# A change to a kernel

A Trainium2 kernel in raw Bass. Each change is traced through the code before it is run; then its result is given, and at the end why.

## The inputs

From the reference program:

~~~python
kernel_name = 'mk_macaron_d1_jaxref_r8_4f74c4'
~~~

The reference program's inputs, by name, type and shape:

~~~text
L0_attn_x: float32 [32, 256, 128]
L0_attn_gamma: float32 [128]
L0_attn_W_qkv: float32 [128, 3072]
L0_attn_W_gates: float32 [128, 16]
L0_attn_b_gates: float32 [16]
L0_attn_W_out: float32 [1024, 128]
L0_ffn_W_r: float32 [128, 128]
L0_ffn_W_k: float32 [128, 128]
L0_ffn_W_v: float32 [128, 128]
L0_ffn_mu_r: float32 [128]
L0_ffn_mu_k: float32 [128]
~~~

## The kernel

This version passes the check below.

~~~python
import numpy as np
import concourse.bass as bass
from concourse import mybir
from contextlib import ExitStack
TOKENS, DIM, HEADS, HEAD_DIM = 8192, 128, 16, 64
SEQ, WINDOW = 256, 32
GROUP = 512
GROUPS = TOKENS // GROUP
TILES = GROUP // 128
QUADS = TILES
FIRST, LAST = -3, GROUPS + 1
LOOP_FROM, LOOPS = 2, 5
HQ = HEADS * WINDOW
EPS = 1e-5
NEG = -1e30
C_IDENT, C_EYE, C_MASK, C_BLOCK, C_SEL, C_KEYS, C_END = 0, 128, 160, 416, 544, 560, 688
WORK = [(0, "F"), (0, "out"), (0, "v1"), (0, "k2"),
        (1, "F"), (1, "out"), (1, "r2"), (1, "v2"),
        (2, "F"), (2, "out"), (2, "zT"), (2, "G"), (2, "T1"),
        (3, "F"), (3, "out"), (3, "T2"), (3, "k1"), (3, "r1")]
WORK_BANK = {use: 6 + i % 2 for i, use in enumerate(WORK)}
def constants():
    p = np.arange(128)
    c = np.zeros((128, C_END), np.float32)
    c[:, C_IDENT:C_IDENT + 128] = np.eye(128)
    c[:, C_EYE:C_EYE + 32] = (p[:, None] % 32) == np.arange(32)[None]
    query, key, own = p[:, None] % 32, p[None] % 32, p[:, None] < 32
    seen = np.where(own, key <= query, key >= query)
    c[:, C_MASK:C_MASK + 128] = np.where(seen, 0.0, NEG)
    c[:, C_MASK + 128:C_MASK + 256] = np.where(seen & (own | (p[None] >= 32)), 0.0, NEG)
    c[:, C_BLOCK:C_BLOCK + 128] = (p[:, None] // 32) == (p[None] // 32)
    c[:, C_SEL:C_SEL + HEADS] = (p[:, None] % HEADS) == np.arange(HEADS)[None]
    j, q = p[:, None] % 32, np.arange(32)[None]
    after = p[:, None] >= 32
    for k, half in enumerate((j <= q, j >= q, j <= q, (j >= q) & after)):
        c[:, C_KEYS + 32 * k:C_KEYS + 32 * k + 32] = np.where(half, 0.0, NEG)
    return c
def macaron(nc, x_in, gamma, w_qkv, w_gates, b_gates, w_out, w_r, w_k, w_v, mu_r, mu_k, consts, out):
    dt = mybir.dt
    f32, f32r, bf16, f16, i32 = dt.float32, dt.float32r, dt.bfloat16, dt.float16, dt.int32
    ALU, ACT, AX = mybir.AluOpType, mybir.ActivationFunctionType, mybir.AxisListType
    x_tiles = x_in.rearrange("b (n p) c -> p (b n) c", p=128)
    out_tiles = out.rearrange("b (n p) c -> p (b n) c", p=128)
    ctx = ExitStack()
    with ctx:
        def sb(name, shape, dtype=f32):
            return ctx.enter_context(nc.sbuf_tensor(name, shape, dtype))
        def sem(name):
            return ctx.enter_context(nc.semaphore(name))
        cst = sb("cst", [128, C_END])
        ident = cst[:, C_IDENT:C_IDENT + 128]
        keys_seen = cst[:, C_KEYS:C_KEYS + 128].rearrange("p (f i q) -> p f i q", f=2, i=2)
        sel = cst[:, C_SEL:C_SEL + HEADS].unsqueeze(2).to_broadcast([128, HEADS, WINDOW])
        eye_bf = sb("eye_bf", [128, 32], bf16)
        mask_bf = sb("mask_bf", [128, 2, 128], bf16)
        blocks_r = sb("blocks_r", [128, 128], f32r)
        gam = sb("gam", [128, 1])
        mu = sb("mu", [128, 2])
        gate_bias = sb("gate_bias", [128, HEADS])
        wg = sb("wg", [128, HEADS])
        fold_qk = [sb(n, [128, HEADS, 128], f32r) for n in ("fold_qk_hi", "fold_qk_lo")]
        fold_vo = sb("fold_vo", [128, HEADS, 128])
        ffn_wT = sb("ffn_wT", [128, 3, 128])
        x = sb("x", [128, TOKENS // 128, DIM])
        t = [sb(f"t{i}", [128, HEADS, GROUP]) for i in range(2)]
        zT = [sb(f"zT{i}", [128, WINDOW + GROUP]) for i in range(2)]
        z_own = [sb(f"z_own{i}", [128, TILES, 2, DIM], f16) for i in range(2)]
        z_prev = [sb(f"z_prev{i}", [128, TILES, 2, DIM], f16) for i in range(2)]
        zT_hi = sb("zT_hi", [128, GROUP], f32r)
        zT_lo = sb("zT_lo", [128, GROUP], f32r)
        z = sb("z", [128, TILES, DIM])
        z_parts = sb("z_parts", [128, TILES, 2, DIM], f16)
        gate = [sb(f"gate{i}", [128, TILES, HEADS]) for i in range(2)]
        U = sb("U", [128, HEADS, 4, WINDOW])
        P = [sb(f"P{i}", [128, 2, HQ]) for i in range(2)]
        P_hi = sb("P_hi", [128, 2, HQ], f16)
        P_lo = sb("P_lo", [128, 2, HQ], f16)
        shift_rows = sb("shift_rows", [128, HQ], f32r)
        factor_rows = sb("factor_rows", [128, HQ], f32r)
        m_half = sb("m_half", [128, 2 * HEADS])
        m_full = sb("m_full", [128, HEADS])
        m_parts = sb("m_parts", [128, 2 * HEADS], f32r)
        m_turned = sb("m_turned", [128, 32])
        d_half = sb("d_half", [128, 2 * HEADS])
        den = sb("den", [128, HEADS])
        f_full = sb("f_full", [128, HEADS])
        f_parts = sb("f_parts", [128, 2 * HEADS], f32r)
        f_turned = sb("f_turned", [128, 32])
        stats = sb("stats", [128, 3 * TILES, 6])
        mean_var = sb("mean_var", [128, 3 * TILES, 2])
        ra, rt, nscale, nbias = (sb(n, [128, 3 * TILES]) for n in ("ra", "rt", "nscale", "nbias"))
        pause = sb("pause", [128, 4])
        act_pause = sb("act_pause", [128, 3])
        pool_pause = sb("pool_pause", [128, 1])
        y = [sb(f"y{i}", [128, TILES, DIM]) for i in range(2)]
        yT = [sb(f"yT{i}", [128, 2, SEQ + 1]) for i in range(2)]
        xr = [sb(f"xr{i}", [128, GROUP]) for i in range(2)]
        xk = [sb(f"xk{i}", [128, GROUP]) for i in range(2)]
        kact = [sb(f"kact{i}", [128, GROUP]) for i in range(2)]
        tanh_r = [sb(f"tanh_r{i}", [128, GROUP]) for i in range(2)]
        stage = t[1][:, :, :].rearrange("p h n -> p (h n)")
        wqkv_st = stage[:, 0:3072]
        wT_st = stage[:, 3072:6144].rearrange("p (j c) -> p j c", c=128)
        wout_st = stage[:, 6144:7168].rearrange("p (j c) -> p j c", c=128)
        ffn_st = stage[:, 7168:7552].rearrange("p (j c) -> p j c", c=128)
        ps = ctx.enter_context(nc.psum_tensor("ps", [128, 8, 512], f32))
        S = ps[:, 0:2, :]
        def prod(i):
            return ps[:, 2 + i, :]
        def work(q, kind):
            return ps[:, WORK_BANK[q, kind], :]
        s_const, s_ffn_weights, s_weights, s_load0, s_load1, s_loadrest = (
            sem(n) for n in ("s_const", "s_ffn_weights", "s_weights", "s_load0", "s_load1", "s_loadrest"))
        s_pad, s_scaled, s_tr, s_trc = (sem(n) for n in ("s_pad", "s_scaled", "s_tr", "s_trc"))
        s_fold, s_foldhi, s_foldlo, s_foldvo = (sem(n) for n in ("s_fold", "s_foldhi", "s_foldlo", "s_foldvo"))
        s_scores, s_shiftrows, s_shift, s_exp, s_mask = (
            sem(n) for n in ("s_scores", "s_shiftrows", "s_shift", "s_exp", "s_mask"))
        s_frows, s_factor, s_pn, s_phi, s_plo = (sem(n) for n in ("s_frows", "s_factor", "s_pn", "s_phi", "s_plo"))
        s_u, s_uev, s_t, s_tev, s_out, s_outadd = (sem(n) for n in ("s_u", "s_uev", "s_t", "s_tev", "s_out", "s_outadd"))
        s_z, s_zTp, s_zT, s_zsplit, s_zhi, s_zlo, s_zk = (
            sem(n) for n in ("s_z", "s_zTp", "s_zT", "s_zsplit", "s_zhi", "s_zlo", "s_zk"))
        s_gp, s_g, s_gexp, s_stat = (sem(n) for n in ("s_gp", "s_g", "s_gexp", "s_stat"))
        s_y, s_yTp, s_yT, s_diff, s_mix, s_kp, s_relu, s_kact, s_rp, s_th, s_vp, s_gv, s_x = (
            [sem(f"{n}{i + 1}") for i in range(2)]
            for n in ("s_y", "s_yTp", "s_yT", "s_diff", "s_mix", "s_kp", "s_relu", "s_kact", "s_rp", "s_th", "s_vp",
                      "s_gv", "s_x"))
        s_link, s_store = sem("s_link"), sem("s_store")
        def group(s):
            return 0 <= s < GROUPS
        def scored(s, q):
            return 0 <= QUADS * s + q + 1 < QUADS * GROUPS
        def projected(s, q):
            return 0 <= QUADS * s + q - 1 < QUADS * GROUPS
        def heads_of(s, q):
            ahead = 2 if q == 3 else 1
            return (ahead, [4 * ((q + 1) % 4) + j for j in range(4)]) if group(s + ahead) else (ahead, [])
        def loop_slots(engine, slot):
            for s in range(FIRST, LOOP_FROM):
                slot(s, s)
            with engine.Fori(0, LOOPS) as it:
                for k in range(2):
                    slot(it * 2 + (LOOP_FROM + k), LOOP_FROM + k)
            for s in range(LOOP_FROM + 2 * LOOPS, LAST + 1):
                slot(s, s)
        def fold_heads(dst, odd, hb):
            return dst[:, 8 * hb + odd:8 * hb + odd + 7:2, :]
        def fold_bank(bank):
            return ps[:, bank, :].rearrange("p (j c) -> p j c", c=128)
        block = ctx.enter_context(nc.Block())
        @block.sync
        def _(sp):
            sp.dma_start(x[:, 0:TILES, :], x_tiles[:, 0:TILES, :]).then_inc(s_load0, 16)
            sp.dma_start(ffn_st[:, 0, :], w_r).then_inc(s_ffn_weights, 16)
            sp.dma_start(ffn_st[:, 1, :], w_k).then_inc(s_ffn_weights, 16)
            sp.dma_start(ffn_st[:, 2, :], w_v).then_inc(s_ffn_weights, 16)
            sp.dma_start(cst[:, :], consts).then_inc(s_const, 16)
            sp.dma_start(wqkv_st, w_qkv).then_inc(s_weights, 16)
            sp.dma_start(x[:, TILES:2 * TILES, :], x_tiles[:, TILES:2 * TILES, :]).then_inc(s_load1, 16)
            sp.dma_start(wout_st, w_out.rearrange("(j p) c -> p j c", p=128)).then_inc(s_weights, 16)
            sp.dma_start(x[:, 2 * TILES:, :], x_tiles[:, 2 * TILES:, :]).then_inc(s_loadrest, 16)
            def slot(g, s):
                cur = s % 2
                if group(s - 2):
                    sp.wait_ge(s_x[1], g - 1)
                    rows = bass.ds(TILES * (g - 2), TILES)
                    sp.dma_start(out_tiles[:, rows, :], x[:, rows, :]).then_inc(s_store, 16)
                if group(s + 2):
                    sp.wait_ge(s_zlo, g + 3)
                    if group(s):
                        sp.wait_ge(s_u, QUADS * g + QUADS)
                    sp.dma_start(z_own[cur][:, :, :, :], z_parts[:, :, :, :]).then_inc(s_zk, 16)
                    sp.dma_start(z_prev[cur][32:128, :, :, :], z_parts[0:96, :, :, :]).then_inc(s_zk, 16)
                    sp.dma_start(z_prev[cur][0:32, 1:TILES, :, :], z_parts[96:128, 0:TILES - 1, :, :]).then_inc(s_zk, 16)
            loop_slots(sp, slot)
            sp.wait_ge(s_store, 16 * GROUPS)
        @block.tensor
        def _(pe):
            mm = pe.matmul
            holder = {}
            def take(bank):
                if holder.get(bank) is not None:
                    pe.wait_ge(*holder[bank])
            pe.wait_ge(s_const, 16)
            pe.wait_ge(s_ffn_weights, 16 * 5)
            for j in range(3):
                i = pe.transpose(ps[:, 7, 128 * j:128 * j + 128], ffn_st[:, j, :], ident)
            i.then_inc(s_tr, 1)
            holder[7] = (s_trc, 1)
            def transpose_weights():
                pe.wait_ge(s_scaled, 1)
                for b in range(6):
                    for j in range(4):
                        c = 128 * (4 * b + j)
                        i = pe.transpose(ps[:, b, 128 * j:128 * j + 128], wqkv_st[:, c:c + 128], ident)
                    i.then_inc(s_tr, 1)
            def fold_weights():
                def fold(bank, j, odd, a, b):
                    rows = slice(64 * odd, 64 * odd + 64)
                    c = 128 * (j % 4)
                    return mm(ps[:, bank, c:c + 128], a(j)[rows, :], b(j)[rows, :], start=True, stop=True)
                def wq(j):
                    return wT_st[:, j, :]
                def wk(j):
                    return wT_st[:, 8 + j, :]
                def wv(j):
                    return wT_st[:, 16 + j, :]
                def wo(j):
                    return wout_st[:, j, :]
                pe.wait_ge(s_trc, 7)
                for j in range(8):
                    for odd in range(2):
                        i = fold(2 * odd + j // 4, j, odd, wq, wk)
                i.then_inc(s_fold, 1)
                for j in range(4):
                    for odd in range(2):
                        i = fold(4 + odd, j, odd, wv, wo)
                i.then_inc(s_fold, 1)
                pe.wait_ge(s_foldhi, 1)
                pe.wait_ge(s_foldlo, 1)
                for j in range(4, 8):
                    for odd in range(2):
                        i = fold(odd, j, odd, wv, wo)
                i.then_inc(s_fold, 1)
                pe.wait_ge(s_foldvo, 2)
            def slot(g, s):
                cur, nxt = s % 2, (s + 1) % 2
                if s >= LOOP_FROM and group(s + 2):
                    for i in range(4):
                        holder[2 + i] = (s_uev, 16 * g - 3 + i)
                    holder[6], holder[7] = (s_relu[0], g + 3), (s_th[0], g + 3)
                def turn(q, kind, src, done, value, made, freed):
                    pe.wait_ge(made, value)
                    bank = work(q, kind)
                    take(WORK_BANK[q, kind])
                    for i in range(TILES):
                        op = pe.transpose(bank[:, 128 * i:128 * i + 128], src[:, i, :], ident)
                    op.then_inc(done, 1)
                    holder[WORK_BANK[q, kind]] = (freed, value)
                def ffn_k(q, kind, layer, gg):
                    pe.wait_ge(s_mix[layer], gg + 1)
                    take(WORK_BANK[q, kind])
                    mm(work(q, kind), ffn_wT[:, 1, :], xk[layer][:, :], start=True, stop=True).then_inc(s_kp[layer], 1)
                    holder[WORK_BANK[q, kind]] = (s_relu[layer], gg + 1)
                def by_tile(q, kind, src, weights, done):
                    take(WORK_BANK[q, kind])
                    for i in range(TILES):
                        c = slice(128 * i, 128 * i + 128)
                        op = mm(work(q, kind)[:, c], src[:, c], weights, start=True, stop=True)
                    op.then_inc(done, 1)
                def ffn_r(q, kind, layer, gg):
                    by_tile(q, kind, xr[layer], ffn_wT[:, 0, :], s_rp[layer])
                    holder[WORK_BANK[q, kind]] = (s_th[layer], gg + 1)
                def ffn_v(q, kind, layer, gg):
                    pe.wait_ge(s_kact[layer], gg + 1)
                    by_tile(q, kind, kact[layer], ffn_wT[:, 2, :], s_vp[layer])
                    holder[WORK_BANK[q, kind]] = (s_gv[layer], gg + 1)
                def gates(q):
                    pe.wait_ge(s_zT, g + 3)
                    take(WORK_BANK[q, "G"])
                    for i in range(TILES):
                        tokens = zT[cur][:, WINDOW + 128 * i:WINDOW + 128 * i + 128]
                        op = mm(work(q, "G")[:, 16 * i:16 * i + 16], tokens, wg[:, :], start=True, stop=True)
                    op.then_inc(s_gp, 1)
                    holder[WORK_BANK[q, "G"]] = (s_g, g + 3)
                def units(q, late):
                    if q == 0 and not late and group(s + 2):
                        ffn_v(0, "v1", 0, g + 2)
                    if q == 0 and late and group(s - 2):
                        ffn_k(0, "k2", 1, g - 2)
                    if q == 1 and not late and group(s - 2):
                        ffn_r(1, "r2", 1, g - 2)
                    if q == 1 and late and group(s - 2):
                        ffn_v(1, "v2", 1, g - 2)
                    if q == 2 and not late and group(s + 2):
                        turn(2, "zT", z, s_zTp, g + 3, s_z, s_zT)
                    if q == 2 and late and group(s + 2):
                        gates(2)
                    if q == 2 and late and group(s + 3):
                        turn(2, "T1", y[0], s_yTp[0], g + 4, s_y[0], s_yT[0])
                    if q == 3 and not late and group(s - 1):
                        turn(3, "T2", y[1], s_yTp[1], g, s_y[1], s_yT[1])
                    if q == 3 and not late and group(s + 3):
                        ffn_k(3, "k1", 0, g + 3)
                    if q == 3 and late and group(s + 3):
                        ffn_r(3, "r1", 0, g + 3)
                def scores(q):
                    nq = (q + 1) % 4
                    own = cur if q < 3 else nxt
                    quad = QUADS * g + q + 1
                    if (s, q) == (-1, 3):
                        for i in range(2):
                            rows = slice(32 * i, 32 * i + 32)
                            every_head = eye_bf[rows, :].unsqueeze(1).to_broadcast([32, HEADS, 32])
                            mm(S[:, i, :], mask_bf[rows, int(nq % 2 == 0), :], every_head, start=True, stop=False,
                               skip_group_check=True)
                    else:
                        pe.wait_ge(s_mask, quad)
                    if q == 3:
                        pe.wait_ge(s_tev, HEADS * (g + 2))
                    for i in range(2):
                        for j in range(4):
                            b = 4 * nq + j
                            keys = 32 * (b + 1 - i)
                            op = mm(S[32 * j:32 * j + 32, i, :], zT[own][:, keys:keys + 32],
                                    t[own][:, :, 32 * b:32 * b + 32], start=False, stop=True, skip_group_check=True)
                        op.then_inc(s_scores, 1)
                def folded_queries(q):
                    ahead, heads = heads_of(s, q)
                    if heads and q == 3:
                        pe.wait_ge(s_zsplit, g + ahead + 1)
                    for j, h in enumerate(heads):
                        take(2 + j)
                        mm(prod(j), fold_qk[1][:, h, :], zT_hi[:, :], start=True, stop=False)
                        mm(prod(j), fold_qk[0][:, h, :], zT_lo[:, :], start=False, stop=False)
                        mm(prod(j), fold_qk[0][:, h, :], zT_hi[:, :], start=False, stop=True).then_inc(s_t, 1)
                        holder[2 + j] = (s_tev, HEADS * (g + ahead) + h + 1)
                def products(q):
                    quad = QUADS * g + q
                    if q == 0:
                        pe.wait_ge(s_zk, 48 * (g + 1))
                    pe.wait_ge(s_phi, quad + 1)
                    for b in range(4):
                        take(2 + b)
                    sides = (z_own[cur], z_prev[cur])
                    for low in range(2):
                        for i in range(2):
                            for b in range(4):
                                r = slice(32 * b, 32 * b + 32)
                                mm(prod(b), sides[i][r, q, low, :], P_hi[r, i, :], start=(low == 0 and i == 0),
                                   stop=False)
                    pe.wait_ge(s_plo, quad + 1)
                    for i in range(2):
                        for b in range(4):
                            r = slice(32 * b, 32 * b + 32)
                            op = mm(prod(b), sides[i][r, q, 0, :], P_lo[r, i, :], start=False, stop=(i == 1))
                    op.then_inc(s_u, 1)
                    for b in range(4):
                        holder[2 + b] = (s_uev, 4 * quad + b + 1)
                for q in range(QUADS):
                    quad = QUADS * g + q
                    if scored(s, q):
                        scores(q)
                    if group(s):
                        pe.wait_ge(s_frows, quad + 1)
                        take(WORK_BANK[q, "F"])
                        mm(work(q, "F"), blocks_r[:, :], factor_rows[:, :], start=True, stop=True).then_inc(s_factor, 1)
                        holder[WORK_BANK[q, "F"]] = (s_pn, quad + 1)
                    if projected(s, q):
                        pe.wait_ge(s_uev, 4 * quad)
                        take(WORK_BANK[q, "out"])
                        for h in range(HEADS):
                            op = mm(work(q, "out")[:, 0:128], U[:, h, :, :].rearrange("p b q -> p (b q)"),
                                    fold_vo[:, h, :], start=(h == 0), stop=(h == HEADS - 1))
                        op.then_inc(s_out, 1)
                        holder[WORK_BANK[q, "out"]] = (s_outadd, quad)
                    if scored(s, q):
                        pe.wait_ge(s_shiftrows, quad + 2)
                        for i in range(2):
                            mm(S[:, i, :], blocks_r[:, :], shift_rows[:, :], start=False, stop=True,
                               skip_group_check=True).then_inc(s_shift, 1)
                    folded_queries(q)
                    units(q, False)
                    if group(s):
                        products(q)
                    units(q, True)
                    if (s, q) == (-3, 3):
                        transpose_weights()
                    if (s, q) == (-2, 0):
                        fold_weights()
            loop_slots(pe, slot)
        @block.scalar
        def _(act):
            act.dma_start(mu[:, 0:1], mu_r.rearrange("(p a) -> p a", a=1)).then_inc(s_ffn_weights, 16)
            act.dma_start(mu[:, 1:2], mu_k.rearrange("(p a) -> p a", a=1)).then_inc(s_ffn_weights, 16)
            act.dma_start(gam[:, :], gamma.rearrange("(p a) -> p a", a=1)).then_inc(s_weights, 16)
            act.dma_start(wg[:, :], w_gates).then_inc(s_weights, 16)
            act.dma_start(gate_bias[:, :], b_gates.rearrange("(a h) -> a h", a=1).to_broadcast([128, HEADS])
                          ).then_inc(s_weights, 16)
            act.wait_ge(s_tr, 1)
            act.activation(ffn_wT[:, 0:2, :], ps[:, 7, 0:256].rearrange("p (j c) -> p j c", c=128), ACT.Copy)
            act.activation(ffn_wT[:, 2, :], ps[:, 7, 256:384], ACT.Copy, scale=0.25).then_inc(s_trc, 1)
            act.wait_ge(s_pad, 1)
            def copy_transposes():
                for b in range(6):
                    act.wait_ge(s_tr, b + 2)
                    act.activation(wT_st[:, 4 * b:4 * b + 4, :], fold_bank(b), ACT.Copy,
                                   scale=HEAD_DIM ** -0.5 if b < 2 else 1.0).then_inc(s_trc, 1)
            def copy_folded():
                act.wait_ge(s_fold, 1)
                for odd in range(2):
                    for hb in range(2):
                        op = act.activation(fold_heads(fold_qk[0], odd, hb), fold_bank(2 * odd + hb), ACT.Copy)
                op.then_inc(s_foldhi, 1)
                for hb in range(2):
                    act.wait_ge(s_fold, 2 + hb)
                    for odd in range(2):
                        op = act.activation(fold_heads(fold_vo, odd, hb), fold_bank(odd + (4 if hb == 0 else 0)),
                                            ACT.Copy)
                    op.then_inc(s_foldvo, 1)
            def slot(g, s):
                cur, nxt = s % 2, (s + 1) % 2
                def normalise(which, dst, gg, done):
                    act.wait_ge(s_stat, g + 1 - FIRST)
                    act.activation(act_pause[:, which:which + 1], cst[:, 0:1], ACT.Copy)
                    for i in range(TILES):
                        c = TILES * which + i
                        rows = x[:, bass.ds(TILES * gg + i, 1), :]
                        op = act.activation(dst[:, i:i + 1, :], rows, ACT.Identity, scale=nscale[:, c:c + 1],
                                            bias=nbias[:, c:c + 1])
                    op.then_inc(done, 1)
                def turned(q, kind, layer, gg):
                    act.wait_ge(s_yTp[layer], gg + 1)
                    act.activation(yT[layer][:, :, 1:], work(q, kind).rearrange("p (b n) -> p b n", b=2),
                                   ACT.Copy).then_inc(s_yT[layer], 1)
                def relu(q, kind, layer, gg):
                    act.wait_ge(s_kp[layer], gg + 1)
                    act.activation(kact[layer][:, :], work(q, kind), ACT.Relu).then_inc(s_relu[layer], 1)
                def tanh(q, kind, layer, gg, first):
                    if not first:
                        act.wait_ge(s_x[layer], gg)
                    act.wait_ge(s_rp[layer], gg + 1)
                    act.activation(tanh_r[layer][:, :], work(q, kind), ACT.Tanh, scale=0.5).then_inc(s_th[layer], 1)
                for q in range(QUADS):
                    quad = QUADS * g + q
                    if q == 2 and group(s + 2):
                        normalise(2, z, g + 2, s_z)
                    if q == 2 and group(s + 3):
                        normalise(0, y[0], g + 3, s_y[0])
                    if q == 3 and group(s - 1):
                        normalise(1, y[1], g - 1, s_y[1])
                    if group(s):
                        act.wait_ge(s_pn, quad + 1)
                        act.activation(P_hi[:, :, :], P[q % 2][:, :, :], ACT.Copy).then_inc(s_phi, 1)
                    if scored(s, q):
                        for i in range(2):
                            act.wait_ge(s_shift, 2 * quad + 3 + i)
                            act.activation(P[(q + 1) % 2][:, i, :], S[:, i, :], ACT.Exp).then_inc(s_exp, 1)
                        if scored(s, q + 1):
                            act.wait_ge(s_exp, 2 * quad + 4)
                            for i in range(2):
                                op = act.activation(S[:, i, :].rearrange("p (h n) -> p h n", n=WINDOW),
                                                    keys_seen[:, 1 - q % 2, i, :].unsqueeze(1).to_broadcast(
                                                        [128, HEADS, WINDOW]), ACT.Copy)
                            op.then_inc(s_mask, 1)
                    ahead, heads = heads_of(s, q)
                    for j, h in enumerate(heads):
                        act.wait_ge(s_t, HEADS * (g + ahead) + h + 1)
                        act.activation(t[(s + ahead) % 2][:, h, :], prod(j), ACT.Copy).then_inc(s_tev, 1)
                    if q == 2 and group(s + 2):
                        act.wait_ge(s_zTp, g + 3)
                        act.activation(zT[cur][:, WINDOW:], work(2, "zT"), ACT.Copy).then_inc(s_zT, 1)
                    if q == 1 and group(s - 2):
                        tanh(1, "r2", 1, g - 2, s == 2)
                    if q == 3 and group(s - 1):
                        turned(3, "T2", 1, g - 1)
                    if q == 3 and group(s + 3):
                        relu(3, "k1", 0, g + 3)
                    if group(s):
                        act.wait_ge(s_u, quad + 1)
                        for b in range(4):
                            act.activation(U[:, :, b, :], prod(b).rearrange("p (h q) -> p h q", q=WINDOW),
                                           ACT.Copy).then_inc(s_uev, 1)
                    if q == 0 and group(s - 2):
                        relu(0, "k2", 1, g - 2)
                    if q == 2 and group(s + 3):
                        turned(2, "T1", 0, g + 3)
                    if q == 2 and group(s + 2):
                        if s > -2:
                            act.wait_ge(s_zk, 48 * (g + 2))
                        act.activation(z_parts[:, :, 0, :], z[:, :, :], ACT.Copy).then_inc(s_zhi, 1)
                        act.wait_ge(s_g, g + 3)
                        act.activation(gate[cur][:, :, :], gate[cur][:, :, :], ACT.Exp, scale=-1.0).then_inc(s_gexp, 1)
                    if q == 3 and group(s + 3):
                        tanh(3, "r1", 0, g + 3, s == -3)
                    if (s, q) == (-3, 3):
                        copy_transposes()
                    if (s, q) == (-2, 0):
                        copy_folded()
            loop_slots(act, slot)
        @block.vector
        def _(dve):
            links = [0, 0]
            def link(op):
                links[0] += 1
                count = links[0] + links[1]
                op.then_inc(s_link, 1)
                yield
                dve.wait_ge(s_link, count)
            def together(*chains):
                chains = list(chains)
                while chains:
                    chains = [c for c in chains if next(c, "end") != "end"]
            for i in range(2):
                dve.memset(zT[i][:, 0:WINDOW], 0.0)
                dve.memset(z_prev[i][0:32, 0:1, :, :], 0.0)
                dve.memset(yT[i][:, :, 0:1], 0.0)
            dve.memset(mean_var[:, :, :], 1.0).then_inc(s_pad, 1)
            dve.wait_ge(s_pad, 1)
            def copy_constants():
                dve.wait_ge(s_const, 16)
                dve.tensor_copy(eye_bf[:, :], cst[:, C_EYE:C_EYE + 32])
                dve.tensor_copy(mask_bf[:, :, :], cst[:, C_MASK:C_MASK + 256].rearrange("p (k n) -> p k n", k=2))
                dve.tensor_copy(blocks_r[:, :], cst[:, C_BLOCK:C_BLOCK + 128])
            def scale_weights():
                dve.wait_ge(s_weights, 16 * 5)
                together(link(dve.tensor_scalar(wg[:, :], wg[:, :], gam[:, 0:1], None, ALU.mult)))
                dve.tensor_scalar(wqkv_st, wqkv_st, gam[:, 0:1], None, ALU.mult).then_inc(s_scaled, 1)
            def fold_low():
                dve.wait_ge(s_foldhi, 1)
                for odd in range(2):
                    for hb in range(2):
                        op = dve.tensor_tensor(fold_heads(fold_qk[1], odd, hb), fold_bank(2 * odd + hb),
                                               fold_heads(fold_qk[0], odd, hb).bitcast(f32), ALU.subtract)
                op.then_inc(s_foldlo, 1)
            def slot(g, s):
                cur, nxt = s % 2, (s + 1) % 2
                def moments(which, gg, tiles):
                    for i in tiles:
                        op = dve.bn_stats(stats[:, TILES * which + i, :], x[:, bass.ds(TILES * gg + i, 1), :])
                    return op
                def first_moments():
                    if group(s + 3):
                        if s < 0:
                            dve.wait_ge((s_load0, s_load1, s_loadrest)[s + 3], 16)
                        if not group(s - 1):
                            dve.memset(pause[:, 0:1], 0.0)
                            moments(0, g + 3, range(TILES)).then_inc(s_link, 1)
                            links[0] += 1
                    if group(s - 1):
                        dve.wait_ge(s_outadd, QUADS * g - 1)
                        dve.memset(pause[:, 1:2], 0.0)
                        if group(s + 3):
                            moments(0, g + 3, range(TILES))
                        moments(1, g - 1, range(TILES - 1)).then_inc(s_link, 1)
                        links[0] += 1
                def statistics():
                    if not (group(s + 3) or group(s + 2) or group(s - 1)):
                        return
                    if group(s + 2):
                        dve.wait_ge(s_x[0], g + 3)
                    if group(s - 1):
                        dve.wait_ge(s_outadd, QUADS * g)
                    dve.memset(pause[:, 2:3], 0.0)
                    if group(s - 1):
                        op = moments(1, g - 1, [TILES - 1])
                    if group(s + 2):
                        op = moments(2, g + 2, range(TILES))
                    if group(s - 1) or group(s + 2):
                        yield from link(op)
                    else:
                        dve.wait_ge(s_link, links[0] + links[1])
                    dve.memset(pause[:, 3:4], 0.0)
                    for which, there in enumerate((group(s + 3), group(s - 1), group(s + 2))):
                        for i in range(TILES * there):
                            op = dve.bn_aggr(mean_var[:, TILES * which + i, :], stats[:, TILES * which + i, :])
                    yield from link(op)
                    mean, var = mean_var[:, :, 0], mean_var[:, :, 1]
                    yield from link(dve.tensor_scalar(ra[:, 8:12], var[:, 8:12], EPS, 1e-24 / DIM, ALU.add, ALU.mult))
                    dve.tensor_scalar(ra[:, 0:8], var[:, 0:8], EPS, None, ALU.add)
                    yield from link(dve.tensor_tensor(ra[:, 8:12], var[:, 8:12], ra[:, 8:12], ALU.max))
                    yield from link(dve.tensor_scalar(nscale[:, :].bitcast(i32), ra[:, :].bitcast(i32), -0.5,
                                                      float(0x5F3759DF), ALU.mult, ALU.add))
                    for _ in range(3):
                        yield from link(dve.tensor_tensor(rt[:, :], nscale[:, :], nscale[:, :], ALU.mult))
                        yield from link(dve.scalar_tensor_tensor(rt[:, :], rt[:, :], -0.5, ra[:, :], ALU.mult, ALU.mult))
                        yield from link(dve.scalar_tensor_tensor(nscale[:, :], rt[:, :], 1.5, nscale[:, :], ALU.add,
                                                                 ALU.mult))
                    dve.scalar_tensor_tensor(nbias[:, :], mean, -1.0, nscale[:, :], ALU.mult, ALU.mult
                                             ).then_inc(s_stat, 1)
                def maxima(q):
                    for i in range(2):
                        dve.wait_ge(s_scores, 2 * (QUADS * g + q) + 3 + i)
                        op = dve.tensor_reduce(m_half[:, HEADS * i:HEADS * i + HEADS],
                                               S[:, i, :].rearrange("p (h n) -> p h n", n=32),
                                               AX.X, ALU.max, negate=True, apply_transpose=True)
                    yield from link(op)
                    dve.tensor_tensor(m_parts[:, 0:HEADS], m_half[:, 0:HEADS], m_half[:, HEADS:], ALU.min)
                    yield from link(dve.tensor_tensor(m_full[:, :], m_half[:, 0:HEADS], m_half[:, HEADS:], ALU.min))
                    yield from link(dve.tensor_tensor(m_parts[:, HEADS:], m_full[:, :], m_parts[:, 0:HEADS].bitcast(f32),
                                                      ALU.subtract))
                    yield from link(dve.transpose(m_turned[:, :], m_parts[:, :].bitcast(f32)))
                    dve.tensor_tensor(shift_rows[:, :].rearrange("p (h q) -> p h q", q=32), sel,
                                      m_turned[:, :].unsqueeze(1).to_broadcast([128, HEADS, 32]), ALU.mult
                                      ).then_inc(s_shiftrows, 1)
                def sums(q):
                    own, nq = (cur if q < 3 else nxt), (q + 1) % 4
                    if q == 3:
                        dve.wait_ge(s_gexp, g + 2)
                    for i in range(2):
                        dve.wait_ge(s_exp, 2 * (QUADS * g + q) + 3 + i)
                        op = dve.tensor_reduce(d_half[:, HEADS * i:HEADS * i + HEADS],
                                               P[(q + 1) % 2][:, i, :].rearrange("p (h n) -> p h n", n=32),
                                               AX.X, ALU.add, apply_transpose=True)
                    yield from link(op)
                    yield from link(dve.tensor_tensor(den[:, :], d_half[:, 0:HEADS], d_half[:, HEADS:], ALU.add))
                    yield from link(dve.scalar_tensor_tensor(den[:, :], gate[own][:, nq, :], 1.0, den[:, :], ALU.add,
                                                             ALU.mult))
                    yield from link(dve.reciprocal(f_full[:, :], den[:, :]))
                    yield from link(dve.tensor_copy(f_parts[:, 0:HEADS], f_full[:, :]))
                    yield from link(dve.tensor_tensor(f_parts[:, HEADS:], f_full[:, :], f_parts[:, 0:HEADS].bitcast(f32),
                                                      ALU.subtract))
                    yield from link(dve.transpose(f_turned[:, :], f_parts[:, :].bitcast(f32)))
                    dve.tensor_tensor(factor_rows[:, :].rearrange("p (h q) -> p h q", q=32), sel,
                                      f_turned[:, :].unsqueeze(1).to_broadcast([128, HEADS, 32]), ALU.mult
                                      ).then_inc(s_frows, 1)
                def mix(layer, gg):
                    dve.wait_ge(s_diff[layer], gg + 1)
                    before = yT[layer][:, :, 0:SEQ]
                    diff = xk[layer][:, :].rearrange("p (b n) -> p b n", b=2)
                    dve.scalar_tensor_tensor(xr[layer][:, :].rearrange("p (b n) -> p b n", b=2), diff,
                                             mu[:, 0:1], before, ALU.mult, ALU.add)
                    dve.scalar_tensor_tensor(diff, diff, mu[:, 1:2], before, ALU.mult, ALU.add).then_inc(s_mix[layer], 1)
                def gated(q, kind, layer, gg):
                    dve.wait_ge(s_th[layer], gg + 1)
                    dve.wait_ge(s_vp[layer], gg + 1)
                    dve.scalar_tensor_tensor(tanh_r[layer][:, :], tanh_r[layer][:, :], 1.0, work(q, kind), ALU.add,
                                             ALU.mult).then_inc(s_gv[layer], 1)
                if s == FIRST:
                    first_moments()
                    together(statistics())
                    copy_constants()
                    scale_weights()
                    dve.wait_ge(s_ffn_weights, 16 * 5)
                for q in range(QUADS):
                    quad = QUADS * g + q
                    if q == 2 and group(s - 2):
                        gated(1, "v2", 1, g - 2)
                    if scored(s, q):
                        together(maxima(q))
                    if group(s):
                        dve.wait_ge(s_factor, quad + 1)
                        dve.tensor_tensor(P[q % 2][:, :, :], P[q % 2][:, :, :],
                                          work(q, "F").unsqueeze(1).to_broadcast([128, 2, HQ]), ALU.mult
                                          ).then_inc(s_pn, 1)
                    if q == 0 and group(s - 2):
                        mix(1, g - 2)
                    if q == 3 and group(s + 3):
                        mix(0, g + 3)
                    if q == 0 and s > FIRST:
                        first_moments()
                    if group(s):
                        dve.wait_ge(s_phi, quad + 1)
                        dve.tensor_tensor(P_lo[:, :, :], P[q % 2][:, :, :], P_hi[:, :, :], ALU.subtract
                                          ).then_inc(s_plo, 1)
                    if q == 3 and group(s + 2):
                        dve.wait_ge(s_zhi, g + 3)
                        dve.tensor_tensor(z_parts[:, :, 1, :], z[:, :, :], z_parts[:, :, 0, :], ALU.subtract
                                          ).then_inc(s_zlo, 1)
                    if projected(s, q):
                        tile = TILES * g + (q - 1)
                        dve.wait_ge(s_out, quad)
                        dve.tensor_tensor(x[:, bass.ds(tile, 1), :], x[:, bass.ds(tile, 1), :],
                                          work(q, "out")[:, 0:128].unsqueeze(1), ALU.add).then_inc(s_outadd, 1)
                    beside = statistics() if q == 1 and s > FIRST else iter(())
                    if scored(s, q):
                        for _ in sums(q):
                            next(beside, None)
                    together(beside)
                    if q == 0 and group(s + 2):
                        gated(0, "v1", 0, g + 2)
                    if q == 2 and group(s + 2):
                        dve.wait_ge(s_zT, g + 3)
                        together(link(dve.tensor_copy(zT_hi[:, :], zT[cur][:, WINDOW:])))
                        dve.tensor_tensor(zT_lo[:, :], zT[cur][:, WINDOW:], zT_hi[:, :].bitcast(f32), ALU.subtract
                                          ).then_inc(s_zsplit, 1)
                        dve.wait_ge(s_gp, g + 3)
                        dve.tensor_tensor(gate[cur][:, :, :],
                                          work(2, "G")[:, 0:64].rearrange("p (a h) -> p a h", h=HEADS),
                                          gate_bias[:, :].unsqueeze(1).to_broadcast([128, TILES, HEADS]),
                                          ALU.add).then_inc(s_g, 1)
                    if (s, q) == (-2, 1):
                        fold_low()
            for s in range(FIRST, LOOP_FROM):
                slot(s, s)
            base = links[0]
            links[0] = 0
            with dve.Fori(0, LOOPS) as it:
                links[1] = it * LINKS + base
                for k in range(2):
                    slot(it * 2 + (LOOP_FROM + k), LOOP_FROM + k)
            assert links[0] == LINKS, links[0]
            links[0], links[1] = base + LOOPS * LINKS, 0
            for s in range(LOOP_FROM + 2 * LOOPS, LAST + 1):
                slot(s, s)
        @block.gpsimd
        def _(pool):
            pool.wait_ge(s_const, 16)
            def slot(g, s):
                def difference(layer, gg):
                    pool.wait_ge(s_yT[layer], gg + 1)
                    pool.tensor_tensor(xk[layer][:, :].rearrange("p (b n) -> p b n", b=2), yT[layer][:, :, 1:],
                                       yT[layer][:, :, 0:SEQ], ALU.subtract).then_inc(s_diff[layer], 1)
                def square(layer, gg):
                    pool.wait_ge(s_relu[layer], gg + 1)
                    pool.tensor_tensor(kact[layer][:, :], kact[layer][:, :], kact[layer][:, :],
                                       ALU.mult).then_inc(s_kact[layer], 1)
                def add(layer, gg):
                    pool.wait_ge(s_gv[layer], gg + 1)
                    pool.tensor_tensor(pool_pause[:, :], cst[:, 0:1], cst[:, 0:1], ALU.mult)
                    rows = x[:, bass.ds(TILES * gg, TILES), :]
                    pool.tensor_tensor(rows, rows, tanh_r[layer][:, :].rearrange("p (n c) -> p n c", c=DIM),
                                       ALU.add).then_inc(s_x[layer], 1)
                if group(s + 2):
                    square(0, g + 2)
                if group(s - 2):
                    difference(1, g - 2)
                if group(s + 2):
                    add(0, g + 2)
                if group(s - 2):
                    square(1, g - 2)
                    add(1, g - 2)
                if group(s + 3):
                    difference(0, g + 3)
            loop_slots(pool, slot)
LINKS = 120
_INS = ['L0_attn_x', 'L0_attn_gamma', 'L0_attn_W_qkv', 'L0_attn_W_gates', 'L0_attn_b_gates', 'L0_attn_W_out',
        'L0_ffn_W_r', 'L0_ffn_W_k', 'L0_ffn_W_v', 'L0_ffn_mu_r', 'L0_ffn_mu_k']
def kernel(**inputs):
    import numpy as _np
    import concourse.bacc as _bacc
    from concourse import mybir as _mybir
    from concourse.bass_utils import run_bass_kernel_spmd as _run
    nc = _bacc.Bacc("TRN2", target_bir_lowering=False, num_devices=1)
    arrays, args = {}, []
    named = [(n, _np.ascontiguousarray(inputs[n])) for n in _INS] + [("constants", constants())]
    for name, a in named:
        arrays[f"in_{name}_dram"] = a
        args.append(nc.dram_tensor(f"in_{name}_dram", a.shape, _mybir.dt.from_np(a.dtype), kind="ExternalInput").ap())
    args.append(nc.dram_tensor("out_0_dram", (32, 256, 128), _mybir.dt.float32, kind="ExternalOutput").ap())
    macaron(nc, *args)
    r = _run(nc, [arrays], core_ids=[0])
    return r.results[0]["out_0_dram"]
~~~

## The check

Each version is built for the chip and then run in the instruction-level simulator with its race detector on. The run must end, and the outputs must be finite and agree with the reference within bounds. A version can fail by a data race, a semaphore race, a deadlock, NaN or inf, wrong values, a read of memory that it has not written, or a refusal by the build. The simulator fills memory that was never written with NaN and refuses most reads of bytes that still belong to an earlier tile.

## Change 1, to the kernel above

~~~diff
--- before.py
+++ after.py
@@ -435,13 +435,6 @@
                         for i in range(2):
                             act.wait_ge(s_shift, 2 * quad + 3 + i)
                             act.activation(P[(q + 1) % 2][:, i, :], S[:, i, :], ACT.Exp).then_inc(s_exp, 1)
-                        if scored(s, q + 1):
-                            act.wait_ge(s_exp, 2 * quad + 4)
-                            for i in range(2):
-                                op = act.activation(S[:, i, :].rearrange("p (h n) -> p h n", n=WINDOW),
-                                                    keys_seen[:, 1 - q % 2, i, :].unsqueeze(1).to_broadcast(
-                                                        [128, HEADS, WINDOW]), ACT.Copy)
-                            op.then_inc(s_mask, 1)
                     ahead, heads = heads_of(s, q)
                     for j, h in enumerate(heads):
                         act.wait_ge(s_t, HEADS * (g + ahead) + h + 1)
@@ -455,6 +448,13 @@
                         turned(3, "T2", 1, g - 1)
                     if q == 3 and group(s + 3):
                         relu(3, "k1", 0, g + 3)
+                    if scored(s, q + 1):
+                        act.wait_ge(s_exp, 2 * quad + 4)
+                        for i in range(2):
+                            op = act.activation(S[:, i, :].rearrange("p (h n) -> p h n", n=WINDOW),
+                                                keys_seen[:, 1 - q % 2, i, :].unsqueeze(1).to_broadcast(
+                                                    [128, HEADS, WINDOW]), ACT.Copy)
+                        op.then_inc(s_mask, 1)
                     if group(s):
                         act.wait_ge(s_u, quad + 1)
                         for b in range(4):
~~~

### Trace

1. The diff has two hunks, both in the scalar engine's `slot`.
   - Hunk 1 removes the mask block. It held `act.wait_ge(s_exp, 2 * quad + 4)`, two ACT.Copy writes of `keys_seen` into `S[:, i, :]` (PSUM banks 0 and 1), and `then_inc(s_mask, 1)`. It stood inside `if scored(s, q):`, directly after the two Exp activations.
   - Hunk 2 inserts the same lines after the `heads` evictions, the zT copy, `tanh` r2, `turned` T2 and `relu` k1, and before the `s_u` wait. Its guard is now `if scored(s, q + 1):` alone, at the level of the `for q` body.

2. Operand legality: the activations are unchanged. They write fp32 to PSUM from SBUF `cst`, which ACT may do. `cst` is loaded before ACT gets here, because ACT waited on `s_tr`, whose transposes follow PE's `pe.wait_ge(s_const, 16)`. No new name appears and no space changes.

3. Question: does the later position make a cycle in a middle trip, say s=5?
   - q=0: ACT does Exp, then four `t` evictions waiting on `s_t`. PE issues `folded_queries(0)` before `products(0)` and before the next `scores(1)`. The mask then comes before ACT's `s_u` wait. No cycle.
   - q=1: ACT's `tanh(1, "r2", ...)` waits on `s_rp[1]`. PE issues that `ffn_r` in `units(1, False)`, ahead of `scores(2)`, which is what needs this mask.
   - q=2: the zT copy waits on `s_zTp`, which PE's `turn` raises in `units(2, False)`, ahead of `scores(3)`.
   - q=3: T2 and k1 are likewise in `units(3, False)`, ahead of the next slot's `scores(0)`.
   The move in position closes no cycle on these lines.

4. Question: does the guard change which (s, q) run the block? `scored(s, q)` is 0 <= 4s+q+1 < 64. The old block needed both 4s+q+1 and 4s+q+2 in [0, 64). The new one needs only 4s+q+2 in [0, 64).
   - Last end: (15,2) gives 63 and 64, so neither version runs it. (15,1) gives 62 and 63, so both run it.
   - First end: (-1,3) gives 0 and 1, so both run it. (-1,2) gives -1 and 0: the old version skipped it, and the new one runs it.
   One extra trip exists, at s=-1, q=2.

5. That extra trip: `quad` = 4·(-1)+2 = -2, so the wait is `s_exp >= 0`, which holds at once. ACT writes banks 0 and 1 and raises `s_mask` from 0 to 1. No Exp has run yet.

6. What does PE do with banks 0 and 1 around then? In (-1,3), `scores(3)` takes the special branch `if (s, q) == (-1, 3):`. It issues two mask matmuls to `S[:, i, :]` with `start=True` and does not wait on `s_mask`, that wait being in the `else`. Ordering against ACT's new write would have to come from another semaphore.

7. Candidates on PE before those matmuls, in (-1,2):
   - `folded_queries(2)` waits through `take` on `s_tev` values of earlier heads. ACT's evictions for (-1,2) come before the moved block.
   - `turn(2, "zT", ...)` waits on `s_z`, raised by `normalise` at the head of q=2, before the block.
   - `gates(2)` waits `s_zT >= 2`, raised by ACT's zT copy, still before the block.
   - `turn(2, "T1", ...)` waits `s_y[0] >= 3`, also raised by `normalise`, and takes bank 6, whose holder is `(s_zT, 2)`.
   - In (-1,3), `pe.wait_ge(s_tev, HEADS * (g + 2))` is 16. It comes after the mask matmuls, and its last increment precedes the block.
   ACT's first later increment in that q is `s_yT[0]` from `turned` T1. PE first waits on its value 3 in `take` for k1, in `units(3, False)`, well after the mask and score matmuls. Nothing orders PE's write after ACT's.

8. In the other direction, ACT waits on nothing from PE's (-1,3) before its write: the last PE signal it consumed is `s_zTp`. So ACT's Copy into banks 0 and 1 and PE's start matmuls on the same banks, all 128 partitions, are unordered. In time they are near too: once the zT copy ends, ACT goes straight to S while PE does four small gate matmuls and four transposes. The Trainium skill's PSUM page says that two engines on one bank and quadrant at once are not arbitrated and raise a collision error, and the conflict here is exactly a TensorE write against a ScalarE write.

9. Earlier users of banks 0 and 1 were checked as well. The fold results are read by ACT itself and by DVE's `fold_low`. PE waits for `s_foldlo` before the third `s_fold`, and ACT waits for that third value. So the extra ACT write is ordered after `fold_low`'s reads.

10. The extra count also lasts. At (0,0), `quad` is 1 and PE waits `s_mask >= 1`, which the extra trip already met. The mask that should gate it is ACT's from (-1,3), which stands after the Exp reads of S, the evictions, and k1. PE's score matmuls can therefore write S while ACT is reading it with Exp or before ACT has refilled it. Every later trip stays one ahead: for quad n PE needs mask n, while ACT's count is already n after only n-1 proper masks. That is a second unordered pair on the same banks.

11. Is it a semaphore race instead? Only ACT increments `s_mask`, in its own order, and nothing clears it, so the increments themselves are ordered. A hang is not suggested, since the count is too high rather than too low. Wrong scores could follow, but the unordered accesses come earlier.

12. Weighing: the first fault met is the ACT write to banks 0 and 1 at (-1,2) against PE's `start=True` matmuls at (-1,3), unordered on every schedule. The early passing of `s_mask` at (0,0) follows it. The forecast is a data race on PSUM reported by the race detector.

Verdict before the run: it fails with a data race (chance of passing: 3 in 100).

### Result

The version failed with a data race.

~~~text
PsumBankConflict: PSUM bank conflict (core 0): PE WRITE(ps) and the earlier Activation WRITE(ps) both use PSUM bank 0, partitions 0-31, and nothing orders them: the earlier instruction is Activation instruction #73 and engine PE is only synchronized with Activation instructions through #72.
Prior Instruction I-3515 : ACT Activation wait:S[s_exp]>=0 out=[dt.float32@ps_set:[[4096, 128], [1, 512]]] in=[dt.float32@cst_set+624:[[688, 128], [0, 16], [1, 32]], 0, 1, 0] func=ActivationFunctionType.Copy 
Current Instruction I-365 :  PE Matmult out=[dt.float32@ps_set:[[4096, 128], [1, 512]]] in=[dt.bfloat16@eye_bf_set:[[32, 32], [0, 16], [1, 32]], dt.bfloat16@mask_bf_set+128:[[256, 32], [1, 128]]] start_tensor_calc=True stop_tensor_calc=False tile_size=(32, 128) tile_position=(0, 0) 
~~~

## Trying a fix

Steps 4 to 8 found it: Activation instruction #73, waiting `s_exp` >= 0, is the extra copy at (-1,2), and PE, synchronized through #72, starts bank 0 with `mask_bf`. The guard must again require both conditions; this also cures the count of step 10.

~~~diff
--- before.py
+++ after.py
@@ -449,5 +449,5 @@
                     if q == 3 and group(s + 3):
                         relu(3, "k1", 0, g + 3)
-                    if scored(s, q + 1):
+                    if scored(s, q) and scored(s, q + 1):
                         act.wait_ge(s_exp, 2 * quad + 4)
                         for i in range(2):
~~~

At (-1,2) `scored(s, q)` is false, so no copy precedes PE's first mask matmuls, and `s_mask` first rises at (-1,3), as `scores(0)` of slot 0 expects. The later position stays. Its risk is a deadlock: the evictions, zT, r2, T2 and k1 now come before the mask. PE issues all their producers before the next `scores`, and the DVE and Pool work they need does not depend on that next `scores`, so a pass is expected. Chance of passing: 95 in 100.

The patched version passed the check.

The patched version passed, though it was not run on a chip. The run confirms that the later position of the mask block builds, ends and agrees with the reference once `scored(s, q)` is back in the guard. It does not measure the fault of step 10 separately. The patch cures the fault by removing the extra write and its increment; it adds no wait and gives up no part of the move. The code shows no other place to mend.

## Why change 1 failed

The deciding rule is on the Trainium skill's PSUM page: two engines on one bank and quadrant at once are not arbitrated and raise `PSUM_COLLISION`. Before the change, the enclosing `if scored(s, q):` protected these lines, since it kept ACT's copies off S before the first start matmuls. If the accesses overlap on a chip, that error is raised and, by the same page, the ScalarE write is mostly dropped.

The trace in hindsight. The forecast was right. Step 4 decided it, by testing the lost half of the guard at (-1,2), and steps 5 to 8 named the pair that the race detector reported. Those steps hold. The first result settles that no PE wait covers the extra write. It does not reach step 10's second fault, `s_mask` one ahead from (0,0) on, because the run stopped earlier.

To carry over. When a block moves out of a nested `if`, evaluate the old combined guard and the new one at both ends of the pipeline, and check any extra trip for a wait of zero or less and for a semaphore count that stays ahead.
